# A change to a kernel

A Trainium2 kernel in raw Bass. Each change is traced through the code before it is run; then its result is given, and at the end why.

## The inputs

From the reference program:

~~~python
kernel_name = 'mk_flamingo_gated_d4_seqx_r4_d1a5c8'
~~~

The reference program's inputs, by name, type and shape:

~~~text
x: float32 [2, 1024, 256]
ctx_1024: float32 [2, 64, 256]
fside_BxS2_0: float32 [2, 64]
mask_BxSxS2_ik1: int32 [2, 1024, 64]
g_xattn: float32 [4]
g_ffn: float32 [4]
L0_xattn_Wq: float32 [256, 256]
L0_xattn_Wk: float32 [256, 256]
L0_xattn_Wv: float32 [256, 256]
L0_xattn_Wo: float32 [256, 256]
L0_ffn_Wg: float32 [8, 256]
L0_ffn_W1: float32 [8, 256, 1024]
L0_ffn_b1: float32 [8, 1024]
L0_ffn_W2: float32 [8, 1024, 256]
L0_ffn_b2: float32 [8, 256]
L1_xattn_Wq: float32 [256, 256]
L1_xattn_Wk: float32 [256, 256]
L1_xattn_Wv: float32 [256, 256]
L1_xattn_Wo: float32 [256, 256]
L1_ffn_ln1_w: float32 [256]
L1_ffn_ln2_w: float32 [256]
L1_ffn_Wq: float32 [256, 256]
L1_ffn_bq: float32 [256]
L1_ffn_Wk: float32 [256, 64]
L1_ffn_bk: float32 [64]
L1_ffn_Wv: float32 [256, 64]
L1_ffn_bv: float32 [64]
L1_ffn_qn_w: float32 [16]
L1_ffn_kn_w: float32 [16]
L1_ffn_Wg: float32 [16, 16]
L1_ffn_bg: float32 [16]
L1_ffn_Wo: float32 [256, 256]
L1_ffn_bo: float32 [256]
L1_ffn_Wr: float32 [256, 8]
L1_ffn_br: float32 [8]
L1_ffn_W1: float32 [8, 256, 1024]
L1_ffn_b1: float32 [8, 1024]
L1_ffn_W2: float32 [8, 512, 256]
L1_ffn_b2: float32 [8, 256]
L2_xattn_Wq: float32 [256, 256]
L2_xattn_bq: float32 [256]
L2_xattn_Wk: float32 [256, 256]
L2_xattn_bk: float32 [256]
L2_xattn_Wv: float32 [256, 256]
L2_xattn_bv: float32 [256]
L2_ffn_weight_q: int8 [256, 256]
L2_ffn_weight_scale: float32 [256]
L2_ffn_bias: float32 [256]
L3_xattn_ln_media_w: float32 [256]
L3_xattn_ln_media_b: float32 [256]
L3_xattn_ln_lat_w: float32 [256]
L3_xattn_ln_lat_b: float32 [256]
L3_xattn_Wq: float32 [256, 512]
L3_xattn_Wk: float32 [256, 512]
L3_xattn_Wv: float32 [256, 512]
L3_xattn_Wout: float32 [512, 256]
L3_ffn_gate_w: float32 [16, 256]
L3_ffn_w1: float32 [16, 128, 256]
L3_ffn_w2: float32 [16, 256, 128]
L3_ffn_sfc1: float32 [512, 256]
L3_ffn_sfc2: float32 [512, 256]
L3_ffn_sfc3: float32 [256, 512]
~~~

## The kernel

This version passes the check below. Parts that the changes do not touch are left out, as marked.

~~~python
from contextlib import ExitStack
import numpy as np
import concourse.bass as bass
from concourse import mybir
ALU = mybir.AluOpType
ACT = mybir.ActivationFunctionType
AX = mybir.AxisListType
F32 = mybir.dt.float32
F32R = mybir.dt.float32r
BF16 = mybir.dt.bfloat16
I32 = mybir.dt.int32
U32 = mybir.dt.uint32
I8 = mybir.dt.int8
NT = 16
# ... lines 15 to 21 left out
SML = {}
def _layout(table, items):
    at = 0
    for name, n in items:
        table[name] = (at, n)
        at += n
    return at
NCST = _layout(CST, [
    ("ident", 128), ("hm", 8), ("tri", 128), ("ones", 128), ("rst32", 512), ("rst16", 128),
# ... lines 31 to 48 left out
def attention_units():
# ... lines 50 to 54 left out
    ends = [u for u, (b, j, qc, kt) in enumerate(units) if kt == 4 * qc + 3]
    return units, masked, ends
def build(nc, d, out):
    with ExitStack() as ctx:
# ... lines 59 to 61 left out
        psum = ctx.enter_context(nc.psum_tensor("psum", [128, 8, 512], F32))
# ... lines 63 to 82 left out
        X = view(0, NT, 256)
# ... lines 84 to 106 left out
        ident, ones = cst("ident"), cst("ones")
# ... lines 108 to 114 left out
        s_x, s_bn, s_rs, s_xn = sem("x_tile"), sem("bn_stats"), sem("rstd"), sem("xn_tile")
# ... lines 116 to 139 left out
        def pe_turn(e, r, i, need, src=xn):
# ... lines 141 to 144 left out
            for t in range(2):
                for k in range(2):
                    m = e.transpose(pt[:, t, k, :], src(2 * i + t)[:, 128 * k:128 * k + 128], ident)
            m.then_inc(s_tp, 1)
        def act_turn(e, r, i, cols=None):
# ... lines 150 to 154 left out
            else:
                for k in range(2):
                    m = e.activation(ov[:, :, k, :], pt[:, :, k, :], ACT.Identity, bias=cols[1][:, k:k + 1],
# ... lines 158 to 189 left out
        def dve_begin(e):
            e.wait_ge(s_const, 48)
            e.tensor_copy(idb, ident)
# ... lines 193 to 270 left out
        def act_queries(e, L, c):
# ... lines 272 to 274 left out
            for n in (2 * c, 2 * c + 1):
# ... lines 276 to 278 left out
                if L == 2:
                    e.activation(dst, psum[:, bk, :], ACT.Identity, bias=sml("bqc")[:, o:o + 1]).then_inc(s_q, 1)
# ... lines 281 to 331 left out
        def pe_tr_o(e, L, t):
# ... lines 333 to 337 left out
            for k in range(2):
                m = e.transpose(pt[:, k, :], ON[:, t % 2, 128 * k:128 * k + 128], ident)
# ... lines 340 to 450 left out
        def pe_turn0(e, i):
# ... lines 452 to 455 left out
            elif i >= 6:
                e.wait_ge(s_xt, 8 + i - 1)
            for t in range(2):
                for k in range(2):
                    m = e.transpose(pt[:, t, k, :], xn(2 * i + t)[:, 128 * k:128 * k + 128], ident)
# ... lines 461 to 475 left out
        def pe_xattn0(e):
# ... lines 477 to 485 left out
            for g in range(1, 5):
# ... lines 487 to 489 left out
                for t in range(4 * g - 4, 4 * g):
# ... lines 491 to 495 left out
                    elif t >= 4:
# ... lines 497 to 538 left out
        def pe_xattn(e, L):
            pe_heads(e, L)
            B = 16 * L
            for i in range(NT + 5):
# ... lines 543 to 545 left out
                if 0 <= t < NT:
# ... lines 547 to 549 left out
                    for h in range(2):
# ... lines 551 to 553 left out
                        for q in range(4):
                            m = e.transpose(pt[:, q, :], EXA[:, t % 2, 128 * (4 * h + q):128 * (4 * h + q) + 128], ident)
# ... lines 556 to 717 left out
        f0_OH = [view(f0_w + 64 * i, 8, n) for i, n in enumerate((8, 8, 16))]
        f0_SC = [view(f0_w + 256 + 64 * i, 8, n) for i, n in enumerate((8, 8, 16))]
# ... lines 720 to 778 left out
        def pe_rows(e, x):
            xg = f0_Xg[:, x % 2]
            e.wait_ge(s_rin[x % 2], 32 * (x // 2 + 1))
            for k in range(2):
                if x:
                    e.wait_ge(s_xpd, 3 * (x - 1) + k + 1)
                for a in range(4):
                    m = e.transpose(psum[:, k, 128 * a:128 * a + 128], xg[:, a, 128 * k:128 * k + 128], ident)
# ... lines 787 to 792 left out
            for k in range(2):
                m = e.transpose(p2[:, k, :], xg[0:28, 4, 128 * k:128 * k + 128], ident[0:28, 0:28])
# ... lines 795 to 810 left out
        def pe_down0(e, x):
            e.wait_ge(s_w2d, 2 * x + 2)
            for a in range(5):
# ... lines 814 to 817 left out
                elif a == 1 and x < 7:
                    e.wait_ge(s_xpd, 3 * x + 6)
                elif x:
# ... lines 821 to 1079 left out
        AT_SPREAD = {u + 4: c for c, u in enumerate(ENDS)}
        AT_GATE = {u + (8 if c < 15 else 7): c for c, u in enumerate(ENDS)}
# ... lines 1082 to 1084 left out
        RING1_AT = {s: i for i, s in enumerate(RING1)}
# ... lines 1086 to 1206 left out
        def pe_steps1(e, part):
            PL = psum[:, 0, 0:128].rearrange("p (t e) -> p t e", t=NT)
            for step in ORDER[part]:
# ... lines 1210 to 1212 left out
                elif step[0] == "t":
# ... lines 1214 to 1221 left out
        def pe_ffn1(e):
# ... lines 1223 to 1266 left out
            def turn(j):
# ... lines 1268 to 1270 left out
                for k in range(2):
                    m = e.transpose(psum[:, 0, 128 * k:128 * k + 128], f1_XG[:, j % 2, 128 * k:128 * k + 128], ident)
                m.then_inc(s_bt, 1)
            def up(j):
# ... lines 1275 to 1280 left out
                for c in (1, 0):
                    for f in range(4):
                        for k in range(2):
                            at = 512 * c + 128 * f
                            m = mm(e, psum[:, bk + c, 128 * f:128 * f + 128], f1_WS[:, j % 2, k, at:at + 128],
# ... lines 1286 to 1569 left out
        def pool_ffn1(e):
# ... lines 1571 to 1597 left out
            for u, (b, j, qc, kt) in enumerate(UNITS):
# ... lines 1599 to 1625 left out
        s_qtu, s_qk, s_qm = sem("quant_turned"), sem("quant_kept"), sem("quant_prod")
        s_qsc, s_qbi, s_scp, s_mk = sem("quant_scaled"), sem("quant_biased"), sem("scores_kept"), sem("mask_ready")
        def after2(t):
            return t + 1 + max(t - 3, 0)
        def after8(t):
            return t + 1 + min(t + 4, NT)
        def sp_mid(e):
            e.wait_ge(s_bu, 2 * NB1)
            e.dma_start(m_MI, d["mask"]).then_inc(s_late, 16)
            for t in range(8):
                e.wait_ge(s_gth[t], GTH1[t] + 32)
            e.dma_start(view(oW, 4096), d["w3a"]).then_inc(s_w3, 16)
        def sp_early(e):
            e.dma_start(m_CN, d["ctx"]).then_inc(s_late, 16)
            e.dma_start(view(oA + 1280, 128).bitcast(I32), d["q8"]).then_inc(s_late, 16)
        def dve_early(e, j):
            if j == 2:
                e.wait_ge(s_xb, NT)
                e.wait_ge(s_late, 32)
                settle(e, dve, e.bn_stats(ST[:, 15, :], m_CN))
                e.bn_aggr(MV[:, 15, :], ST[:, 15, :]).then_inc(s_bn, 1)
                e.tensor_copy(m_WB, view(oA + 1280, 2, 64).bitcast(I8)).then_inc(s_wb, 1)
            if j == 3:
                e.tensor_scalar(m_GW, sml("wsb"), TG[:, 6:7], None, ALU.mult)
                e.tensor_scalar(m_GB, sml("q8b"), TG[:, 6:7], None, ALU.mult).then_inc(s_wb, 1)
            if j == 4:
                e.wait_ge(s_rs, 65)
                e.tensor_scalar(m_CN, m_CN, MV[:, 15, 0:1], RS[:, 15:16], ALU.subtract, ALU.mult).then_inc(s_xn, 1)
            if 5 <= j < 5 + NT:
                t = j - 5
                settle(e, dve, e.scalar_tensor_tensor(out=xs(t), in0=xn(t), scalar=TG[:, 5:6], in1=xs(t), op0=ALU.mult,
                                                      op1=ALU.add))
        def dve_combine1(e, t):
            e.wait_ge(s_gth[t % 8], GTH1[t % 8] + 16 * (t // 8 + 1))
            e.scalar_tensor_tensor(out=xs(t), in0=m_G[t], scalar=TG[:, 5:6], in1=xs(t), op0=ALU.mult,
                                   op1=ALU.add).then_inc(s_x, 1)
            e.wait_ge(s_x, 48 + t + 1)
            dve_stats(e, t)
        def act_keys2(e):
            e.wait_ge(s_kb, 3)
            for h in range(8):
                m = e.activation(KB.rearrange("p o b (h l) -> p o b h l", h=8)[:, :, :, h, :],
                                 KC.rearrange("p o (b l) -> p o b l", b=2), ACT.Copy, scale=cst("hm")[:, h:h + 1])
            m.then_inc(s_kb, 1)
        def dve_mid(e):
            for t in range(NT):
                dve_combine1(e, t)
                if t == 1:
                    dve_heads(e, 2)
                if t == 7:
                    e.wait_ge(s_late, 48)
                    e.tensor_scalar(m_AM.rearrange("p t l -> p (t l)"), m_MI, 1.0, NEG, ALU.is_equal,
                                    ALU.mult).then_inc(s_mk, 1)
                if t >= 5 and t % 4 in (1, 2):
                    y = 4 * (t // 4 - 1) + 2 * (t % 4 - 1)
                    dve_norm(e, 65 + 4 * (t // 4), y)
                    dve_norm(e, 65 + 4 * (t // 4), y + 1)
            for t in range(12, NT):
                dve_norm(e, 65 + t - t % 2 + 2, t)
            for i in range(NT + 8):
                t = i
                if t < NT:
                    e.wait_ge(s_scp, t + 1)
                    if t >= 2:
                        e.wait_ge(s_sb, 16 + t - 1)
                    settle(e, dve, e.tensor_reduce(MX[:, t % 2, :], SXA[:, t % 2, :].rearrange("p (h l) -> p h l", h=16),
                                                   AX.X, ALU.max))
                    e.tensor_scalar(MX[:, t % 2, :], MX[:, t % 2, :], NEG * 1e-10, None, ALU.max).then_inc(s_mx, 1)
                t = i - 7
                if 0 <= t < NT:
                    e.wait_ge(s_qbi, t + 1)
# ... lines 1697 to 1702 stand in the diff
                    if t >= 3:
                        e.wait_ge(s_x, 64 + after8(t - 3))
                    e.scalar_tensor_tensor(out=m_V[:, t % 3, :], in0=psum[:, 6, 0:256], scalar=m_XSC[:, t:t + 1],
                                           in1=m_GW, op0=ALU.mult, op1=ALU.mult).then_inc(s_qsc, 1)
                t = i - 3
                if 0 <= t < NT:
                    pv = psum[:, 4, 0:272].rearrange("p (q n) -> p q n", q=8)
                    rc = RC[:, t % 2, :].rearrange("p (q h) -> p q h", h=2)
                    e.wait_ge(s_pv, PVB[2] + t + 1)
                    settle(e, dve, e.reciprocal(rc, pv[:, :, 32:34]))
                    e.tensor_tensor(m_ON[:, t % 2, :].rearrange("p (q h c) -> p q h c", q=8, h=2),
                                    pv[:, :, 0:32].rearrange("p q (h c) -> p q h c", h=2), bc(rc, 3, 16),
                                    ALU.mult).then_inc(s_on, 1)
                    e.wait_ge(s_on, ONB[2] + t + 1)
                    e.scalar_tensor_tensor(out=xs(t), in0=m_ON[:, t % 2, :], scalar=TG[:, 2:3], in1=xs(t), op0=ALU.mult,
                                           op1=ALU.add).then_inc(s_x, 1)
                    e.wait_ge(s_x, 64 + after2(t))
                    dve_stats(e, t)
                t = i - 8
                if 0 <= t < NT:
                    dve_norm(e, 81 + after8(t), t)
                t = i - 4
                if 0 <= t < NT:
                    dve_norm(e, 81 + after2(t), t)
                    e.wait_ge(s_xn, 81 + after2(t))
                    settle(e, dve, e.tensor_reduce(m_AMX[:, t:t + 1], xn(t), AX.X, ALU.max, apply_absolute_value=True))
                    settle(e, dve, e.tensor_scalar(m_XSC[:, t:t + 1], m_AMX[:, t:t + 1], 1e-6, 1.0 / 127, ALU.max, ALU.mult))
                    settle(e, dve, e.reciprocal(m_INV[:, t:t + 1], m_XSC[:, t:t + 1]))
                    if t >= 3:
                        e.wait_ge(s_qh, t - 2)
# ... lines 1733 to 1738 stand in the diff
            for s in range(2):
                e.wait_ge(s_rout[s], ROUT1[s] + 16 * len(range(s, NB1, 2)))
            for t in range(NT):
                if t >= 8:
                    e.wait_ge(s_gth[t % 8], GTH1[t % 8] + 16)
                pool_gather(e, yb1, f1_SLI, t, m_G[t], t % 8)
                if t >= 6 and t % 4 == 2:
                    pool_rstds(e, 65 + t - 2, t - 6, 4)
                if t == 1:
                    e.memset(NMAG, -MAG).then_inc(s_mk, 1)
                    pool_heads(e, 2)
            pool_rstds(e, 65 + 14, 12, 2)
            pool_rstds(e, 65 + 16, 14, 2)
            for i in range(NT + 7):
                t = i
                if t < NT:
                    sv = SXA[:, t % 2, :].rearrange("p (h l) -> p h l", h=16)
                    e.wait_ge(s_mx, 32 + t + 1)
                    e.tensor_tensor(sv, sv, bc(MX[:, t % 2, :], 2, 64), ALU.subtract).then_inc(s_sb, 1)
                t = i - 7
                if 0 <= t < NT:
                    pool_rstd(e, 81 + after8(t), t, 1e-10, 1.0 + 1e-5)
                t = i - 3
                if 0 <= t < NT:
                    pool_rstd(e, 81 + after2(t), t)
                t = i - 6
                if 0 <= t < NT:
                    e.wait_ge(s_qsc, t + 1)
                    e.tensor_tensor(m_V[:, t % 3, :], m_V[:, t % 3, :], m_GB, ALU.add).then_inc(s_qbi, 1)
        def pe_turn6(e, i):
            pt = psum[:, 7, :].rearrange("p (t k q) -> p t k q", t=2, k=2)
            e.wait_ge(s_xn, 81 + after8(2 * i + 1))
            if i:
                e.wait_ge(s_xt, 48 + i)
            for t in range(2):
                for k in range(2):
                    m = e.transpose(pt[:, t, k, :], xn(2 * i + t)[:, 128 * k:128 * k + 128], ident)
            m.then_inc(s_tp, 1)
        def act_turn6(e, i):
            pt = psum[:, 7, :].rearrange("p (t k q) -> p t k q", t=2, k=2)
            ov = XT[:, :, 256 * i:256 * i + 256].rearrange("p k (t q) -> p t k q", t=2)
            e.wait_ge(s_tp, 48 + i + 1)
            for k in range(2):
                m = e.activation(ov[:, :, k, :], pt[:, :, k, :], ACT.Identity, bias=sml("lbc")[:, k:k + 1],
                                 scale=sml("lwc")[:, k:k + 1])
            m.then_inc(s_xt, 1)
        def pe_mid(e):
            pe_heads(e, 2)
            e.wait_ge(s_mk, 2)
            e.wait_ge(s_wb, 2)
            for i in range(NT + 9):
                t = i
                if t < NT:
                    e.wait_ge(s_scp, t) if t else e.wait_ge(s_vp, 3)
                    e.wait_ge(s_q, 16 + 2 * (t // 4) + 2)
                    for k in range(2):
                        mm(e, psum[:, k, :], qT[:, k, 128 * t:128 * t + 128], KB[:, k, t // 8, :], True, False)
                        m = mm(e, psum[:, k, :].rearrange("p (h l) -> p h l", h=8), idb, bc(m_AM[:, t, :], 1, 8), False, True)
                    m.then_inc(s_sc, 1)
                    if t < 3:
                        pe_queries(e, 2, t + 1)
                t = i - 6
                if 0 <= t < NT:
                    e.wait_ge(s_qk, t + 1)
                    e.wait_ge(s_qsc, t) if t else e.wait_ge(s_xt, 48)
                    for k in range(2):
                        m = mm(e, psum[:, 6, 0:256], m_QTT[:, t % 3, k, :], m_WB[:, k, :], k == 0, k == 1)
                    m.then_inc(s_qm, 1)
                t = i - 2
                if 0 <= t < NT:
                    e.wait_ge(s_ex, 32 + t + 1)
                    e.wait_ge(s_ea, 16 + t) if t else e.wait_ge(s_q, 22)
                    for q in range(8):
                        m = e.transpose(psum[:, 2 + q // 4, 128 * (q % 4):128 * (q % 4) + 128],
                                        EXA[:, t % 2, 128 * q:128 * q + 128], ident)
                    m.then_inc(s_te, 1)
                t = i - 3
                if 0 <= t < NT:
                    e.wait_ge(s_ea, 16 + t + 1)
                    e.wait_ge(s_on, ONB[2] + t) if t else e.wait_ge(s_q, 24)
                    for q in range(8):
                        m = mm(e, psum[:, 4, 34 * q:34 * q + 34], EV[:, t % 2, q, :], VP[:, t // 8, q, :], True, True)
                    m.then_inc(s_pv, 1)
                t = i - 5
                if 0 <= t < NT:
                    pb = psum[:, 5, 0:128].bitcast(BF16)
                    e.wait_ge(s_qh, t + 1)
                    if t:
                        e.wait_ge(s_qk, t)
                    for k in range(2):
                        m = e.transpose(pb[:, 128 * k:128 * k + 128], m_QH[:, t % 3, 128 * k:128 * k + 128], idb)
                    m.then_inc(s_qtu, 1)
                if i >= 10 and i % 2 == 0:
                    pe_turn6(e, (i - 10) // 2)
                if i == 17:
# ... lines 1834 to 1841 stand in the diff
            e.wait_ge(s_mk, 2)
            for i in range(NT + 9):
                t = i
                if t < NT:
                    e.wait_ge(s_sc, 32 + t + 1)
                    if t >= 2:
                        e.wait_ge(s_ex, 32 + t - 1)
                    e.activation(SXA[:, t % 2, :], psum[:, 0:2, :].rearrange("p a n -> p (a n)"), ACT.Copy).then_inc(s_scp, 1)
                    if t < 3:
                        act_queries(e, 2, t + 1)
                t = i - 1
                if 0 <= t < NT:
                    e.wait_ge(s_sb, 16 + t + 1)
                    if t >= 2:
                        e.wait_ge(s_te, 32 + t - 1)
                    e.activation(EXA[:, t % 2, :], SXA[:, t % 2, :], ACT.Exp).then_inc(s_ex, 1)
                t = i - 2
                if 0 <= t < NT:
                    e.wait_ge(s_te, 32 + t + 1)
                    if t >= 2:
                        e.wait_ge(s_pv, PVB[2] + t - 1)
                    e.activation(EV[:, t % 2].rearrange("p q n -> p (q n)"), psum[:, 2:4, :].rearrange("p a n -> p (a n)"),
                                 ACT.Copy).then_inc(s_ea, 1)
                t = i - 5
                if 0 <= t < NT:
                    e.wait_ge(s_q1, t + 1)
                    if t >= 3:
                        e.wait_ge(s_qtu, t - 2)
                    e.activation(m_QH[:, t % 3, :], m_Q1[:, t % 3, :], ACT.Identity, bias=NMAG).then_inc(s_qh, 1)
                    e.wait_ge(s_qtu, t + 1)
                    if t >= 3:
                        e.wait_ge(s_qm, t - 2)
                    e.activation(m_QTT[:, t % 3].rearrange("p k n -> p (k n)"), psum[:, 5, 0:128].bitcast(BF16),
                                 ACT.Copy).then_inc(s_qk, 1)
                if i >= 10 and i % 2 == 0:
                    act_turn6(e, (i - 10) // 2)
                if 17 <= i < 23 and STAGES >= 7:
                    act_side3(e, FIRST3[i - 17])
        x3_WQ, x3_WK, x3_WV = view(oW, 2, 512), view(oW + 1024, 2, 512), view(oW + 2048, 2, 512)
        x3_WO, x3_CN, x3_CT = view(oW + 3072, 4, 256), m_CN, view(oCTX, 2, 128)
        x3_K1, x3_K2 = rview(o, 2, 2, 1088), rview(oW + 4096, 2, 2, 1088)
        x3_Q1, x3_Q2 = rview(o + 4352, 3, 2, 512), rview(oAW, 3, 2, 512)
        x3_VF, x3_P, x3_AC = view(o + 7424, 2, 9, 128), view(o + 9728, 4, 2, 512), view(o + 13824, 2, 2, 512)
        x3_MX, x3_M1, x3_NM = view(o + 15872, 4, 2, 3), view(o + 15896, 4, 2), view(o + 15904, 4, 65)
        x3_SM, x3_RC = view(oAW + 3072, 512), view(oAW + 3584, 512)
        x3_OE = [view(oW + 8448 + 1024 * p, 1024) for p in range(3)] + [view(oW + 15360, 1024)]
        s_mi, s_mo, s_lo3 = sem("side_made"), sem("side_kept"), sem("low_parts")
        s_one = sem("ones_rows")
        s_am, s_ar = sem("rough_scores"), sem("rough_maxima")
        s_pa, s_oc = sem("keys_summed"), sem("values_kept")
        s_rc3 = sem("divisors_made")
        FIRST3 = [("k", 0, 0), ("k", 0, 1), ("q", 0, 0), ("v", 0, 0), ("v", 0, 1), ("q", 1, 0), ("k", 0, 2), ("v", 0, 2),
                  ("m", 0, 0)]
        FIRST_BANK3 = (0, 1, 2, 3, 0, 1, 7, 4, 7)
        def side3(G, j):
            n = G // 2
            if j == 3 and G:
                return ("s", G - 1, 0)
            if j == 1 and G + 2 < 16:
                return ("q", G + 2, 0)
            if j in (2, 4, 5) and n + 1 < 8:
                return ("v" if G % 2 else "k", n + 1, (2, 4, 5).index(j))
            if 6 <= j <= 7 and G in (8, 9):
                return ("o", G - 2, j - 6)
            if j == 8 and G + 1 < 16:
                return ("m", G + 1, 0)
            return None
        SIDE3 = FIRST3 + [side3(G, j) for G in range(16) for j in range(9) if side3(G, j)] + [
            ("o", 14, 0), ("s", 15, 0), ("o", 14, 1), ("o", 15, 0), ("o", 15, 1)]
        SIDE3_AT = {s: i for i, s in enumerate(SIDE3)}
        SIDE3_BANK = {s: FIRST_BANK3[i] if i < 9 else 7 for i, s in enumerate(SIDE3)}
        SIDE3_BANK.update({("o", 14, 0): 6, ("s", 15, 0): 0, ("o", 15, 0): 1, ("o", 15, 1): 2})
        SIDE3_WAS = {s: next((x for x in SIDE3[:i][::-1] if SIDE3_BANK[x] == SIDE3_BANK[s]), None) for i, s in enumerate(SIDE3)}
        SIDE3_KEPT = {s: sum({"k": 4, "q": 4, "o": 0}.get(x[0], 1) for x in SIDE3[:i + 1]) for i, s in enumerate(SIDE3)}
        SIDE3_LOW = {s: sum({"k": 2, "q": 2, "m": 1}.get(x[0], 0) for x in SIDE3[:i + 1]) for i, s in enumerate(SIDE3)}
# ... lines 1917 to 1925 left out
        def pe_side3(e, s):
            kind, a, c = s
            bk, was = SIDE3_BANK[s], SIDE3_WAS[s]
            if was is not None:
                if was[0] == "o":
                    e.wait_ge(s_x, 96 + tiles3(was[1], was[2])[1] + 1)
                else:
                    if was[0] in "kqm":
                        e.wait_ge(s_lo3, SIDE3_LOW[was])
                    if was[0] in "vms":
                        e.wait_ge(s_mo, SIDE3_KEPT[was])
            if s == ("o", 14, 0):
                e.wait_ge(s_xt, 61)
            if kind in "kv":
                b, p, rows = a // 4, a % 4, 128 if c < 2 else 64
                src = XT[:, :, 1024 * b + 512 * c:1024 * b + 512 * c + 512] if c < 2 else x3_CT[:, :, 64 * b:64 * b + 64]
# ... lines 1942 to 1945 left out
            elif kind == "v":
# ... lines 1947 to 1950 left out
            elif kind == "q":
# ... lines 1952 to 1955 left out
            elif kind == "m":
                e.wait_ge(s_mx, 48 + a + 1)
                for t in range(4):
                    m = e.transpose(psum[0:65, bk, 128 * t:128 * t + 128], x3_NM[:, t, :], ident)
            elif kind == "s":
                e.wait_ge(s_pa, 8 * a + 8 - (a == 15))
                for x in range(2):
                    m = mm(e, psum[64 * x:64 * x + 64, bk, :], ones[:, 0:64], x3_AC[:, a % 2, x, :], True, a < 15)
                for x in range(2 if a == 15 else 0):
                    m = mm(e, psum[64 * x:64 * x + 64, bk, :], ones[0:64, 0:64], x3_P[0:64, 143 % 4, x, :], False, True)
            else:
                e.wait_ge(s_on, 40 + a + 1 + (c if a == 15 else 0))
                for y, t in enumerate(tiles3(a, c)):
                    for p in range(4):
                        m = mm(e, psum[:, bk, 256 * y:256 * y + 256], x3_OE[p][:, 128 * (t % 8):128 * (t % 8) + 128],
                               x3_WO[:, p, :], p == 0, p == 3)
            m.then_inc(s_mi, 1)
        def act_side3(e, s):
            kind, a, c = s
            if kind == "o":
                return
            bk = SIDE3_BANK[s]
            e.wait_ge(s_mi, SIDE3_AT[s] + 1)
            if kind == "k":
                for x in range(2):
                    e.activation(x3_K1[high3(x), a % 2, x, keys3(c)], psum[high3(x), bk, 0:512 if c < 2 else 64],
                                 ACT.Copy).then_inc(s_mo, 1)
                for x in range(2):
                    e.wait_ge(s_mo, SIDE3_KEPT[s] - 3 + x)
                    e.activation(x3_K1[high3(1 - x), a % 2, x, keys3(c)], x3_K1[high3(x), a % 2, x, keys3(c)],
                                 ACT.Copy).then_inc(s_mo, 1)
            elif kind == "v":
                if c < 2:
                    m = e.activation(x3_VF[:, a % 2, 4 * c:4 * c + 4, :].rearrange("p x n -> p (x n)"), psum[:, bk, :],
                                     ACT.Copy)
                else:
                    m = e.activation(x3_VF[0:64, a % 2, 8, :], psum[0:64, bk, 0:128], ACT.Copy)
                m.then_inc(s_mo, 1)
            elif kind == "q":
                for x in range(2):
                    e.activation(x3_Q1[high3(x), a % 3, x, :], psum[high3(x), bk, :], ACT.Copy).then_inc(s_mo, 1)
                for x in range(2):
                    e.wait_ge(s_mo, SIDE3_KEPT[s] - 3 + x)
                    e.activation(x3_Q2[high3(x), a % 3, x, :], x3_Q1[high3(x), a % 3, x, :], ACT.Copy).then_inc(s_mo, 1)
            elif kind == "m":
                e.activation(x3_Q2[0:64, a % 3, 1, :], psum[0:64, bk, :], ACT.Copy).then_inc(s_mo, 1)
            else:
                if a:
                    e.wait_ge(s_rc3, 4 * a)
                e.activation(x3_SM, psum[:, bk, :], ACT.Copy).then_inc(s_mo, 1)
        def dve_side3(e, s):
            kind, a, c = s
            bk = SIDE3_BANK[s]
            if kind in "kq":
                for x in range(2):
                    r = high3(x)
                    e.wait_ge(s_mo, SIDE3_KEPT[s] - 3 + x)
                    if kind == "k":
                        lo, hi = x3_K2[r, a % 2, x, keys3(c)], x3_K1[r, a % 2, x, keys3(c)]
                    else:
                        lo, hi = x3_Q1[high3(1 - x), a % 3, x, :], x3_Q1[r, a % 3, x, :]
                    e.scalar_tensor_tensor(out=lo, in0=psum[r, bk, 0:64 if (kind, c) == ("k", 2) else 512], scalar=1.0, in1=hi,
                                           op0=ALU.mult, op1=ALU.subtract).then_inc(s_lo3, 1)
            elif kind == "m":
                e.wait_ge(s_mi, SIDE3_AT[s] + 1)
                e.tensor_copy(x3_Q2[64:65, a % 3, 0, :], psum[64:65, bk, :]).then_inc(s_lo3, 1)
            elif kind == "o":
                e.wait_ge(s_mi, SIDE3_AT[s] + 1)
                for y, t in enumerate(tiles3(a, c)):
                    e.scalar_tensor_tensor(out=xs(t), in0=psum[:, bk, 256 * y:256 * y + 256], scalar=TG[:, 3:4], in1=xs(t),
                                           op0=ALU.mult, op1=ALU.add).then_inc(s_x, 1)
# ... lines 2027 to 2032 stand in the diff
            return [0] if j == 8 else [2 * j + 1, 2 * j + 2]
# ... lines 2034 to 2040 stand in the diff
            if at % 17 == 0:
                e.wait_ge(s_lo3, SIDE3_LOW["q", G, 0])
                e.wait_ge(s_mo, SIDE3_KEPT["k", n, 1 if G == 0 else 2])
            if at == 17:
                e.wait_ge(s_ar, 17)
            elif G:
# ... lines 2047 to 2052 stand in the diff
                for t in range(4):
                    for a in range(2):
                        m = mm(e, psum[:, bk, 128 * t + 64 * a:128 * t + 64 * a + 64],
                               x3_Q1[:, G % 3, a, 128 * t:128 * t + 128], x3_K1[:, n % 2, a, 1024:1088], True, True)
            else:
                t, a, c = (i - 1) // 4, (i - 1) // 2 % 2, (i - 1) % 2
                m = mm(e, psum[:, bk, :], x3_Q1[:, G % 3, a, 128 * t:128 * t + 128],
                       x3_K1[:, n % 2, a, 512 * c:512 * c + 512], True, True)
            m.then_inc(s_am, 1)
        def dve_rough3(e, G, i):
            bk, at = rough3(G, i)
            e.wait_ge(s_am, at + 1)
            if i == 0:
                m = e.tensor_reduce(x3_MX[:, :, :, 2], psum[:, bk, :].rearrange("p (t a l) -> p t a l", t=4, a=2), AX.X, ALU.max)
            else:
                t, a, c = (i - 1) // 4, (i - 1) // 2 % 2, (i - 1) % 2
                m = e.tensor_reduce(x3_MX[:, t, a, c:c + 1], psum[:, bk, :], AX.X, ALU.max)
            m.then_inc(s_ar, 1)
        def dve_maxima3(e, G):
            e.wait_ge(s_ar, 17 * G + 17)
            settle(e, dve, e.tensor_reduce(x3_M1, x3_MX, AX.X, ALU.max))
            for a in range(2):
                m = e.tensor_scalar(x3_NM[:, :, 64 * (1 - a)], x3_M1[:, :, a], -1.0, None, ALU.mult)
            m.then_inc(s_mx, 1)
        def pe_scores3(e, G, j):
            n, g, rows = G // 2, 9 * G + j, 128 if j < 8 else 64
            kt = slice(128 * j, 128 * j + rows)
            if g >= 2:
                e.wait_ge(s_ex, 48 + g - 1)
            for a in range(2):
                mm(e, psum[0:rows, 2 * (g % 2) + a, :], x3_K1[:, n % 2, a, kt], x3_Q1[:, G % 3, a, :], True, False)
            if j == 0:
                e.wait_ge(s_mo, SIDE3_KEPT["m", G, 0])
                e.wait_ge(s_lo3, SIDE3_LOW["m", G, 0])
            for a in range(2):
                r = slice(0, 65 if a == 0 else 128)
                m = mm(e, psum[0:rows, 2 * (g % 2) + a, :], x3_K2[r, n % 2, a, kt], x3_Q2[r, G % 3, a, :], False, True)
            m.then_inc(s_sc, 1)
        def values_turn3(j):
            return {3: (0, 1, 2), 6: (3, 4, 5), 8: (6, 7, 8)}.get(j, ())
        def next_turn3(G, j):
            return {2: (0,), 4: (1, 2), 5: (3,)}.get(j, ()) if G == 15 else ()
        def pe_values3(e, G, j):
            n, g, rows = G // 2, 9 * G + j, 128 if j < 8 else 64
            e.wait_ge(s_ex, 48 + g + 1)
            if j == 0 and G:
                e.wait_ge(s_oc, G)
            for a in range(2):
                m = mm(e, psum[64 * a:64 * a + 64, 4, :], x3_VF[0:rows, n % 2, j, 64 * a:64 * a + 64], x3_P[0:rows, g % 4, a, :],
                       j == 0, j == 8)
            m.then_inc(s_pv, 1)
        def act_weigh3(e, G, j):
            g, rows = 9 * G + j, 128 if j < 8 else 64
            e.wait_ge(s_sc, 48 + g + 1)
            if g >= 4:
                e.wait_ge(s_pv, 50 + g - 3)
                e.wait_ge(s_pa, 8 * ((g - 4) // 9) + max((g - 4) % 9, 1))
            bk = 2 * (g % 2)
            e.activation(x3_P[0:rows, g % 4].rearrange("p a n -> p (a n)"),
                         psum[0:rows, bk:bk + 2, :].rearrange("p a n -> p (a n)"), ACT.Exp, scale=0.125).then_inc(s_ex, 1)
        def act_values3(e, G):
            b, p, h = block3(G)
            e.wait_ge(s_pv, 50 + 9 * G + 9)
            e.activation(x3_OE[p][:, 512 * h:512 * h + 512], psum[:, 4, :], ACT.Copy).then_inc(s_oc, 1)
        def quarters3(G, j):
            if G == 15:
                return [0, 1] if j == 3 else [2, 3] if j == 4 else []
            if G % 2:
                return [j - 3] if 3 <= j <= 6 else []
            return [0] if j == 5 else [1, 2] if j == 6 else [3] if j == 7 else []
        def dve_divisors3(e, G, i):
            if i == 0:
                e.wait_ge(s_mo, SIDE3_KEPT["s", G, 0])
                if G:
                    e.wait_ge(s_on, 40 + G)
            e.reciprocal(x3_RC[:, 128 * i:128 * i + 128], x3_SM[:, 128 * i:128 * i + 128]).then_inc(s_rc3, 1)
        def pool_divide3(e, G):
            b, p, h = block3(G)
            e.wait_ge(s_rc3, 4 * G + 4)
            e.wait_ge(s_oc, G + 1)
            ov = x3_OE[p][:, 512 * h:512 * h + 512]
            e.tensor_tensor(ov, ov, x3_RC, ALU.mult).then_inc(s_on, 1)
        def dve_divide3(e, G, c):
            b, p, h = block3(G)
            e.wait_ge(s_rc3, 4 * G + c.stop // 128)
            e.wait_ge(s_oc, G + 1)
            ov = x3_OE[p][:, 512 * h + c.start:512 * h + c.stop]
            e.tensor_tensor(ov, ov, x3_RC[:, c], ALU.mult).then_inc(s_on, 1)
        def pool_sum3(e, G, j):
            g, rows = 9 * G + j, 128 if j < 8 else 64
            ac = x3_AC[0:rows, G % 2]
            e.wait_ge(s_ex, 48 + g + 1)
            if j == 1:
                if G >= 2:
                    e.wait_ge(s_mi, SIDE3_AT["s", G - 2, 0] + 1)
                m = e.tensor_tensor(ac, x3_P[:, (g - 1) % 4], x3_P[:, g % 4], ALU.add)
            else:
                e.wait_ge(s_pa, 8 * G + j - 1)
                m = e.tensor_tensor(ac, ac, x3_P[0:rows, g % 4], ALU.add)
            m.then_inc(s_pa, 1)
        def sp_xattn3(e):
            e.wait_ge(s_xt, 57)
            e.wait_ge(s_x, 96)
            e.dma_start(view(oW + 12288, 3072), d["w3b"][:, 8192:8192 + 3072]).then_inc(s_w3, 16)
            e.wait_ge(s_sc, 48 + 144)
            e.dma_start(view(oW + 4096, 4096), d["w3b"][:, 0:4096]).then_inc(s_wm, 16)
            e.wait_ge(s_x, 112)
            e.dma_start(view(oW + 8192, 4096), d["w3b"][:, 4096:8192]).then_inc(s_wm, 16)
        PL3 = psum[:, 5, 0:256].rearrange("p (t e) -> p t e", t=NT)
        def pe_next3(e, i):
            if i == 1:
                e.wait_ge(s_mo, SIDE3_KEPT["s", 14, 0])
            if i < 8:
                pe_turn(e, 7, i, (s_xn, 113 + 2 * i + 2))
            if i:
                pe_logits(e, 7, 2 * i - 2, PL3, sml("wg3"), 16)
                pe_logits(e, 7, 2 * i - 1, PL3, sml("wg3"), 16)
        def pe_xattn3(e):
# ... lines 2171 to 2182 stand in the diff
            e.wait_ge(s_mo, SIDE3_KEPT[FIRST3[7]])
            e.wait_ge(s_lo3, SIDE3_LOW[FIRST3[7]])
            e.wait_ge(s_one, 1)
            for G in range(16):
                for j in range(9):
                    pe_scores3(e, G, j)
                    if (G, j) == (15, 8):
                        pe_side3(e, ("o", 14, 0))
                    for v in values_turn3(j):
                        pe_values3(e, G, v)
                    if side3(G, j):
                        pe_side3(e, side3(G, j))
                    if j < 8 and G + 1 < 16:
                        for i in rough_step3(j):
                            pe_rough3(e, G + 1, i)
                    if j == 8 and G + 2 < 16:
                        pe_rough3(e, G + 2, 0)
                    for i in next_turn3(G, j):
                        pe_next3(e, i)
            for s in SIDE3[-4:]:
                pe_side3(e, s)
            for i in range(4, 9):
                pe_next3(e, i)
# ... lines 2206 to 2212 stand in the diff
                act_side3(e, s)
            for G in range(16):
                for j in range(9):
                    act_weigh3(e, G, j)
                    if j == 8:
                        act_values3(e, G)
                    if side3(G, j):
                        act_side3(e, side3(G, j))
                    for i in next_turn3(G, j):
                        act_turn(e, 7, i)
            act_side3(e, ("s", 15, 0))
            for i in range(4, 8):
                act_turn(e, 7, i)
# ... lines 2226 to 2232 stand in the diff
            dve_maxima3(e, 0)
            dve_side3(e, FIRST3[8])
            dve_rough3(e, 1, 0)
            for G in range(16):
                for j in range(9):
                    if j == 8 and G + 1 < 16:
                        dve_maxima3(e, G + 1)
                    if side3(G, j):
                        dve_side3(e, side3(G, j))
                    if j == 8 and G + 2 < 16:
                        dve_rough3(e, G + 2, 0)
                    if j < 8 and G + 1 < 16:
                        for i in rough_step3(j):
                            dve_rough3(e, G + 1, i)
                    if G:
                        for i in quarters3(G, j):
                            dve_divisors3(e, G - 1, i)
                    if (G, j) == (15, 4):
                        dve_divide3(e, 14, slice(0, 512))
                    if G in (9, 11) and 2 <= j <= 5:
                        dve_norm(e, 113 + 2 * (G - 9) + j - 1, 2 * (G - 9) + j - 2)
            dve_side3(e, ("o", 14, 0))
            for t in range(8, 10):
                dve_norm(e, 113 + t + 1, t)
            for i in range(2):
                dve_divisors3(e, 15, 2 * i)
                dve_divisors3(e, 15, 2 * i + 1)
                dve_divide3(e, 15, slice(256 * i, 256 * i + 256))
            dve_side3(e, ("o", 14, 1))
            dve_side3(e, ("o", 15, 0))
            for t in range(10, 14):
                dve_norm(e, 113 + t + 1, t)
            dve_side3(e, ("o", 15, 1))
        def pool_xattn3(e):
            e.wait_ge(s_x, 96)
            e.wait_ge(s_xt, 57)
            for n in range(2):
                settle(e, pool, e.tensor_scalar(x3_K2[0:64, n, 1, :], bc(ones[0:64, 0], 1, 1088), 0.0, None, ALU.mult))
                settle(e, pool, e.tensor_copy(x3_K2[64:65, n, 0, :], bc(ones[64:65, 0], 1, 1088)))
                settle(e, pool, e.tensor_copy(x3_K2[0:1, n, 1, :], bc(ones[0:1, 0], 1, 1088)))
            e.sem_inc(s_one, 1)
            for G in range(16):
                for j in range(1, 9):
                    if (G, j) == (15, 8):
                        continue
                    pool_sum3(e, G, j)
                    if 1 <= G < 15 and j == 7:
                        pool_divide3(e, G - 1)
                if G in (8, 9):
                    for i in range(2):
                        for t in tiles3(G - 2, i):
                            pool_rstd(e, 113 + t + 1, t)
            for t in range(8, NT, 2):
                pool_rstds(e, 113 + t + 2, t, 2)
        f3_W1, f3_W2 = view(oW + 4096, 16, 2, 128), view(oW + 8192, 16, 256)
        f3_F1, f3_F2, f3_F3 = view(oW + 12288, 2, 512), view(oW + 13312, 2, 512), view(oW + 14336, 4, 256)
        f3_HS = view(o, 4, 2048)
        f3_w = o + 8192
        f3_Lg, f3_W12 = view(f3_w + 3200, NT, 16), view(f3_w + 3456, 2, NT)
        f3_GW = view(oT + 378, 16)
        f3_SLOT, f3_SLI = view(f3_w + 3488, 32), view(f3_w + 3520, 32).bitcast(U32)
        f3_S1 = view(f3_w + 3600, 2, 512)
        f3_q = f3_w + 4624
        f3_XG, f3_XGT, f3_H = view(f3_q, 4, 256), view(f3_q + 1024, 3, 2, 128), view(f3_q + 1792, 2, 128)
        f3_HTT, f3_Y, f3_SGM = view(f3_q + 2048, 2, 128), view(f3_q + 2304, 3, 256), view(f3_q + 3072, 2, 128)
        f3_G = view(oW + 4096, 32, 256)
        s_sg, s_hs = sem("shared_gate"), sem("shared_h")
        GTH3 = (384, 368, 368, 160, 32, 32, 32, 32)
        RIN3, ROUT3 = (336, 320, 16, 16), (208, 192, 16)
# ... lines 2302 to 2323 left out
        def pe_shared_up(e, n, behind=None):
# ... lines 2325 to 2328 left out
            for i, w in enumerate((f3_F1, f3_F2)):
# ... lines 2330 to 2375 left out
        def pe_ffn3(e):
# ... lines 2377 to 2392 left out
            def turn(j):
# ... lines 2394 to 2396 left out
                for k in range(2):
                    m = e.transpose(psum[:, j % 2, 128 * k:128 * k + 128], f3_XG[:, j % 4, 128 * k:128 * k + 128], ident)
# ... lines 2399 to 2407 left out
            def lift(j):
# ... lines 2409 to 2411 left out
                e.transpose(psum[:, 4 + j % 2, 0:128], f3_H[:, j % 2, :], ident).then_inc(s_bl, 1)
# ... lines 2413 to 2621 left out
def constants():
# ... lines 2623 to 2627 left out
    put("ident", np.eye(128))
# ... lines 2629 to 2646 left out
def lay_out(i):
# ... lines 2648 to 2686 left out
    def put(name, v):
        at, n = SML[name]
        s[:, at:at + n] = v
# ... lines 2690 to 2730 left out
~~~

## The check

Each version is built for the chip and then run in the instruction-level simulator with its race detector on. The run must end, and the outputs must be finite and agree with the reference within bounds. A version can fail by a data race, a semaphore race, a deadlock, NaN or inf, wrong values, a read of memory that it has not written, or a refusal by the build. The simulator fills memory that was never written with NaN and refuses most reads of bytes that still belong to an earlier tile.

## Change 1, to the kernel above

~~~diff
--- before.py
+++ after.py
@@ -1697,6 +1697,9 @@
                     e.tensor_tensor(xs(t), m_V[:, t % 3, :], xs(t), ALU.add).then_inc(s_x, 1)
                     e.wait_ge(s_x, 64 + after8(t))
                     dve_stats(e, t)
+                    if i == 21:
+                        for k in ROUGH_TAKEN[i]:
+                            dve_rough3(e, 0, rough_order3(0)[k])
                 t = i - 6
                 if 0 <= t < NT:
                     e.wait_ge(s_qm, t + 1)
@@ -1733,6 +1736,9 @@
                     e.tensor_scalar(m_Q1[:, t % 3, :], xn(t), m_INV[:, t:t + 1], MAG, ALU.mult, ALU.add).then_inc(s_q1, 1)
                 if 18 <= i and STAGES >= 7:
                     dve_side3(e, FIRST3[i - 18])
+                if i > 21:
+                    for k in ROUGH_TAKEN[i]:
+                        dve_rough3(e, 0, rough_order3(0)[k])
         def pool_mid(e):
             pool_rstd(e, 65, 15)
             e.wait_ge(s_bu, 2 * NB1)
@@ -1834,8 +1840,14 @@
                     e.wait_ge(s_w3, 16)
                     e.wait_ge(s_xt, 52)
                     e.wait_ge(s_scp, NT)
+                if i == 20:
+                    for k in ROUGH_EARLY[i]:
+                        pe_rough3(e, 0, rough_order3(0)[k])
                 if 17 <= i < 23 and STAGES >= 7:
                     pe_side3(e, FIRST3[i - 17])
+                if i > 20:
+                    for k in ROUGH_EARLY[i]:
+                        pe_rough3(e, 0, rough_order3(0)[k])
         def act_mid(e):
             act_keys2(e)
             act_heads(e, 2)
@@ -2027,6 +2039,8 @@
                 for t in tiles3(a, c):
                     e.wait_ge(s_x, 96 + t + 1)
                     dve_stats(e, t)
+        ROUGH_EARLY = {20: (0, 1), 21: (2,), 22: (3,), 23: (4, 5), 24: (6, 7)}
+        ROUGH_TAKEN = {21: (0, 1), 22: (2, 3), 23: (4, 5)}
         def rough_order3(G):
             return list(range(17)) if G else [*range(1, 17), 0]
         def rough_step3(j):
@@ -2034,7 +2048,7 @@
         def rough3(G, i):
             k = rough_order3(G).index(i)
             if G == 0:
-                return (5, 6, 2, 3)[k % 4], k
+                return (2, 5, 3, 6)[k % 4], k
             return 5 + (17 * G + k) % 2, 17 * G + k
         def pe_rough3(e, G, i):
             n, (bk, at) = G // 2, rough3(G, i)
@@ -2047,6 +2061,12 @@
                 e.wait_ge(s_ar, at - 1)
             elif at >= 4:
                 e.wait_ge(s_ar, at - 3)
+            elif at == 1:
+                e.wait_ge(s_qk, NT)
+            elif at == 2:
+                e.wait_ge(s_mo, SIDE3_KEPT["v", 0, 0])
+            elif at == 3:
+                e.wait_ge(s_qsc, NT)
             if i == 0:
                 if G == 0:
                     e.wait_ge(s_mo, SIDE3_KEPT["k", 0, 2])
@@ -2171,12 +2191,12 @@
             e.wait_ge(s_xn, 65)
             e.wait_ge(s_x, 96)
             for k in range(2):
-                m = e.transpose(psum[:, 5, 128 * k:128 * k + 128], x3_CN[:, 128 * k:128 * k + 128], ident)
+                m = e.transpose(psum[:, 4, 128 * k:128 * k + 128], x3_CN[:, 128 * k:128 * k + 128], ident)
             m.then_inc(s_tp, 1)
             e.wait_ge(s_xt, 57)
             pe_side3(e, FIRST3[6])
             pe_side3(e, FIRST3[7])
-            for r in rough_order3(0):
+            for r in rough_order3(0)[8:]:
                 pe_rough3(e, 0, r)
             pe_side3(e, FIRST3[8])
             pe_rough3(e, 1, 0)
@@ -2206,7 +2226,7 @@
         def act_xattn3(e):
             e.wait_ge(s_tp, 57)
             for k in range(2):
-                m = e.activation(x3_CT[:, k, :], psum[:, 5, 128 * k:128 * k + 128], ACT.Identity,
+                m = e.activation(x3_CT[:, k, :], psum[:, 4, 128 * k:128 * k + 128], ACT.Identity,
                                  bias=sml("mbc")[:, k:k + 1], scale=sml("mwc")[:, k:k + 1])
             m.then_inc(s_xt, 1)
             for s in FIRST3[6:]:
@@ -2226,7 +2246,7 @@
         def dve_xattn3(e):
             e.wait_ge(s_x, 96)
             e.memset(x3_NM, 0.0)
-            for i, r in enumerate(rough_order3(0)):
+            for i, r in enumerate(rough_order3(0)[6:]):
                 dve_rough3(e, 0, r)
                 if i == 4:
                     dve_side3(e, FIRST3[6])
~~~

### Trace

1. Hunks in order.
   - `dve_mid`, i = 21: `dve_rough3` for k = 0, 1 inside the t = i-7 block (banks 2 and 5, x3_MX, s_am, s_ar).
   - `dve_mid`, i = 22, 23: k = 2, 3 and then 4, 5, after `dve_side3`.
   - `pe_mid`: k = 0, 1 at i = 20 before `pe_side3`; k = 2, 3, (4,5), (6,7) at i = 21 to 24 after it.
   - Tables ROUGH_EARLY and ROUGH_TAKEN.
   - `rough3`: G = 0 banks become (2, 5, 3, 6).
   - `pe_rough3`: new waits on s_qk, s_mo and s_qsc at at = 1, 2, 3.
   - Context transpose and its ACT read move from bank 5 to bank 4.
   - PE continues at k = 8 and DVE at k = 6 in `xattn3`; `dve_side3(FIRST3[6])` now follows k = 10.

2. Table coverage. `dve_mid` runs i = 0..23, and keys 21, 22, 23 exist. `pe_mid` runs i = 0..24, and keys 20 to 24 exist. PE issues 0..7, then `[8:]` gives 8..16; DVE takes 0..5, then `[6:]` gives 6..16. Each of the 17 scores is made once and reduced once in k order, so s_am and s_ar keep their meaning. At i = 21, t = i-7 = 14, so the guarded block is entered.

3. Operands of k = 0 at PE i = 20. `if at % 17 == 0` waits for s_lo3 >= SIDE3_LOW["q",0,0] and s_mo >= SIDE3_KEPT["k",0,1]. The order is k00, k01, q00, so these are 6 and 8. s_mo 8 covers all four ACT writes of each of k00 and k01, which is K1 columns 0..1023 on both halves. s_lo3 6 is the second DVE write of q00, issued after DVE's wait for s_mo 9 + 1 = 10, so both high parts of Q1 are there too. K2 is not read. Every operand byte has a writer ordered before the read.

4. Does bank 2 still have a reader at k = 0? Its last holder is q00 (FIRST_BANK3[2] = 2). ACT reads it under s_mo 9 and 10; DVE reads it under s_lo3 5 and 6. The same s_lo3 6 wait closes both, the ACT reads by way of DVE's own waits.

5. Bank 5 at k = 1. The last transposes into `pb` are t = 15 at PE i = 20, earlier on that queue; ACT reads them and increments s_qk to 16. `elif at == 1: e.wait_ge(s_qk, NT)` covers that read. ACT's step needs s_q1 16 (DVE i = 19), s_qtu 16 (PE i = 20, already issued) and s_qm 13 (PE i = 18), so it can proceed.

6. Bank 3 at k = 2, PE i = 21. v00 was put there at i = 20 and is read by ACT. Kept counts are 4 + 4 + 4 + 1 = 13, and the at == 2 branch waits for s_mo 13. v01 goes to bank 0 and q10 to bank 1, so neither touches the rough banks.

7. Bank 6 at k = 3, PE i = 22. The last quantised product, t = 15, is issued at PE i = 21 and read by DVE, which increments s_qsc to 16 at DVE i = 21. The wait for NT = 16 is exact, and it is after the product in PE order.

8. Reuse from k = 4. `at - 3` gives s_ar 1, 2, 3, 4 for k = 4..7, and the bank's previous holder is k-4, reduced as number k-3. Last: k = 16 is on bank 2, waits for s_ar 13, and its previous holder was k = 12. The PSUM rule is to guard by bank rather than by address, as the Trainium skill's PSUM page states; each reuse is guarded per bank.

9. Can the new waits form a cycle?
   - PE i = 20 stops for s_lo3 6 from DVE i = 20. DVE i = 20 needs s_qm 15, which PE issues earlier in i = 20, plus s_mo 10 from ACT i = 19, which needs s_mi 3 from PE i = 19. No edge points past the stop.
   - DVE i = 21 needs s_am 2 (PE i = 20), then s_qm 16. PE i = 21 gives that needing s_qk 16 and s_qsc 15 (DVE i = 20).
   - PE i = 22 first runs `pe_turn6(6)`, needing the norm of t = 13 from DVE i = 21, then k = 3 needing s_qsc 16 from the same trip.
   - DVE i = 22 needs s_am 4 from PE i = 22. PE i = 23 needs s_ar 1 and 2 (DVE i = 21). DVE i = 23 first norms t = 15, then q10, then needs s_am 6 from PE i = 23. PE i = 24 needs that norm, then s_ar 3 and 4 from DVE i = 22.
   All edges lead backwards.

10. The tail. PE waits for s_x 96, makes the context transposes and waits for s_xt 57, then k02, v02 and k = 8 onward. DVE reduces 6 to 10, then serves k02, for which s_mi 7 was raised before k = 8. PE's k = 14 needs s_ar 11 (k = 10, before the side step); k = 15 needs s_ar 12, after it. ACT serves k02 from s_mi alone, so nothing stalls. k = 16 waits for KEPT["k",0,2], also supplied by ACT. m00 on bank 7 waits for k02's s_lo3 10, which DVE supplies between k = 10 and k = 11.

11. Bank 4 for the context. Its former holder is `pv`, last read by DVE at i = 18; PE's s_x 96 follows all those reads. v02 then overwrites bank 4 only after s_xt = 56 + 1 = 57, that is, after both ACT reads of the context. `pe_values3` follows the s_mo wait for FIRST3[7]. Leaving bank 5 for the context was needed, since k = 5 may still be unread there, and the move does that.

12. Joining G = 1. Rough (1,0) has at = 17, bank 5 + 17 % 2 = 6, and waits for s_ar 17. `pe_scores3` at g = 1 writes banks 2 and 3 without an s_ex wait. m00 earlier waited for s_mx 49, which `dve_maxima3(0)` raises only after s_ar 17. Both banks are free then.

13. x3_MX is now written at DVE i = 21, before DVE's s_x 96 wait. It spans o+15872 to o+15896. Does a live mid buffer sit there? The placements of m_V, m_Q1 and the small mid tiles are in lines left out, so this cannot be decided. Printed overlays do not collide: x3_AC ends at o+15872, x3_M1 starts at o+15896, and the x3_NM memset starts at o+15904, so the later memset does not erase early maxima.

14. New neighbours on DVE: rough 0, 1 come after `dve_stats` of t = 14 and before the t = 15 product; they write only x3_MX. `dve_maxima3` waits for s_ar 17 before reading it, so the same-engine read-after-write has its semaphore. The operands stay one PSUM input and an SBUF output, legal for the reduction.

15. Weighing. Riskiest is k = 1 into bank 5 right behind ACT's last `pb` read; `e.wait_ge(s_qk, NT)` closes it. The residual doubt is the unseen tenant of x3_MX's bytes. The printed lines show no fault, so the forecast is that the version should pass.

Verdict before the run: it passes the check (chance of passing: 82 in 100).

### Result

The version passed the check. It also gave the right result on a Trainium2 chip.

## Why change 1 passed

A near version failed with a data race:

~~~text
PsumBankConflict: PSUM bank conflict (core 0): PE WRITE(psum) and the earlier DVE READ(psum) both use PSUM bank 5, partitions 0-31, and nothing orders them: the earlier instruction is DVE instruction #1544 and engine PE is only synchronized with DVE instructions through #1540.
Prior Instruction I-20097 : DVE TensorReduce wait:S[rough_scores]>=6 out=[dt.float32@arena_set+48679:[[53200, 128], [1, 1]]] in=[dt.float32@psum_set+2560:[[4096, 128], [1, 512]]] op=AluOpType.max axis=AxisListType.X  update:S[rough_maxima]++1
[cut]
~~~

From that version to this one:

~~~diff
--- before.py
+++ after.py
@@ -2192,5 +2192,5 @@
             e.wait_ge(s_x, 96)
             for k in range(2):
-                m = e.transpose(psum[:, 5, 128 * k:128 * k + 128], x3_CN[:, 128 * k:128 * k + 128], ident)
+                m = e.transpose(psum[:, 4, 128 * k:128 * k + 128], x3_CN[:, 128 * k:128 * k + 128], ident)
             m.then_inc(s_tp, 1)
             e.wait_ge(s_xt, 57)
@@ -2227,5 +2227,5 @@
             e.wait_ge(s_tp, 57)
             for k in range(2):
-                m = e.activation(x3_CT[:, k, :], psum[:, 5, 128 * k:128 * k + 128], ACT.Identity,
+                m = e.activation(x3_CT[:, k, :], psum[:, 4, 128 * k:128 * k + 128], ACT.Identity,
                                  bias=sml("mbc")[:, k:k + 1], scale=sml("mwc")[:, k:k + 1])
             m.then_inc(s_xt, 1)
~~~

The weakest place is the context transpose in `pe_xattn3`. Rough score k = 5 now goes out inside `pe_mid`, and `(2, 5, 3, 6)[k % 4]` puts it in bank 5. DVE reduces it at i = 23, from `ROUGH_TAKEN`. PE then waits `e.wait_ge(s_x, 96)`, but the increment to 96 comes from DVE at i = 22 (t = 15, 64 + 32), before that reduction. No wait ahead of the transposes reaches s_ar 6.

The line that keeps it right is `e.transpose(psum[:, 4, ...` together with ACT's read of the same bank. Bank 4's last `pv` read is DVE's at i = 18, which s_x 96 does cover. Bank 5 is next written by k = 9, which waits s_ar 6.

The near version kept both in bank 5, the only difference. Its message names a TensorReduce with `S[rough_scores]>=6` at psum element 2560 = 5 × 512, so k = 5. PE was ordered only through DVE #1540, and the read is #1544. The PE write is not named, but is likely the context transpose.

The message states the rule, and the skill's PSUM page agrees: PE write and DVE read must be ordered by bank and quadrant. The old kernel kept bank 5 here safely because its rough scores came after the transposes.

The trace in hindsight. The forecast was right, and step 11 decided it: "k = 5 may still be unread there" is the near version's fault, and its bank 4 count (`pv` last read at i = 18, s_x 96 after) holds.

Step 10 is false in "ACT serves k02 from s_mi alone". `act_side3` also waits `e.wait_ge(s_mo, SIDE3_KEPT[s] - 3 + x)`, here 19 and 20 (KEPT is 22). ACT's own two preceding copies supply both, so no stall follows.

Step 13 left open which buffer held x3_MX's bytes, because those placements are left out. The simulator pass settles that for the checker, and the separate chip run gave the right result.

To carry over. When work is moved ahead of a section that reuses its PSUM bank, check that the section's opening waits cover the last read of each moved result, not just of the old tenants.
